# A change to a kernel

A Trainium2 kernel in Tile for eight cores. Each change is traced through the code before it is run; then its result is given, and at the end why.

## The inputs

From the reference program:

~~~python
kernel_name = 'mk_adaln_d1_jaxref_r8_d2fa8e'
~~~

The reference program's inputs, by name, type and shape, before any split over the cores:

~~~text
L0_attn_x: bfloat16 [2, 512, 256]
L0_attn_w_qkv: bfloat16 [256, 768]
L0_attn_w_o: bfloat16 [256, 256]
L0_attn_dw1: bfloat16 [256, 1, 4, 128]
L0_attn_qkw: bfloat16 [1, 4, 128, 4, 16]
L0_attn_dd_w: bfloat16 [256, 1, 64]
L0_ffn_router_w: bfloat16 [256, 8]
L0_ffn_gate_w: bfloat16 [8, 256, 256]
L0_ffn_up_w: bfloat16 [8, 256, 256]
L0_ffn_down_w: bfloat16 [8, 256, 256]
L0_ffn_shared_gate_w: bfloat16 [256, 256]
L0_ffn_shared_up_w: bfloat16 [256, 256]
L0_ffn_shared_down_w: bfloat16 [256, 256]
L0_c: bfloat16 [2, 256]
L0_wmod: bfloat16 [256, 1536]
~~~

## The kernel

This version passes the check below.

~~~python
import numpy as np
from concourse import mybir, bass
from concourse.libnrt import PhysicalAddress, get_dma_mask_from_physical, logical_to_physical_core_id
F32 = mybir.dt.float32
F16 = mybir.dt.float16
BF = mybir.dt.bfloat16
U32 = mybir.dt.uint32
ACTF = mybir.ActivationFunctionType
ALU = mybir.AluOpType
AX = mybir.AxisListType
POOL = mybir.EngineType.Pool
NODE = 128
def input_shard_spec():
    return {"L0_attn_x": ("core_a", ("core_b", "hbm"), None), "L0_c": ("core_a", None)}
def peers(arm):
    base = (arm.logical - arm.logical % 8) % NODE
    return arm.logical % 8, [
        logical_to_physical_core_id(base + r, arm.node_id_4, trn_type="TRN2") for r in range(8)
    ]
def send(src_phys, dst_phys, mask, src, dst, sem):
    legal = get_dma_mask_from_physical(src_phys, dst_phys)
    mask &= legal
    pa = PhysicalAddress.from_phys(dst_phys)
    return bass.RemoteDMATransfer(
        dma_engine_mask=mask, srcs=[src], dsts=[bass.Dst(dst, rid=pa.rid, pnc=pa.pnc, write_sem=sem)]
    )
def bc(ap, axis, n):
    u = ap.unsqueeze(axis)
    shape = list(u.shape)
    shape[axis] = n
    return u.to_broadcast(shape)
def kernel(tc, ins, outs):
    nc = tc.nc
    with (
        tc.sbuf_pool(name="sb", bufs=1) as sb,
        tc.sbuf_pool(name="wk", bufs=2) as wk,
        tc.sbuf_pool(name="wk4", bufs=4) as wk4,
        tc.psum_pool(name="ps", bufs=1) as ps,
    ):
        got = [
            sb.tile([128, 4, 768], F16, name="rq"),
            sb.tile([128, 4, 128], F16, name="rA"),
            sb.tile([128, 4, 128], F16, name="rB"),
            sb.tile([128, 4, 256], F16, name="ro"),
            sb.tile([128, 3, 256], BF, name="fin0"),
            sb.tile([128, 4, 256], BF, name="fin1"),
        ]
        zz = sb.tile([128, 512], F16, name="zz")
        ones = sb.tile([128, 128], F32, name="ones")
        nc.gpsimd.memset(ones[:], 1.0)
        nc.vector.memset(got[4][:], 0.0)
        nc.vector.memset(got[5][:, 0:2, :], 0.0)
        nc.gpsimd.memset(got[5][:, 2:4, :], 0.0)
        nc.vector.memset(zz[:], 0.0)
        with tc.collective(replica_groups=[list(range(8))], shared_outs=[t[:] for t in got], sems=6) as cc:
            with tc.manual_schedule():
                body(tc, nc, cc, ins, outs, sb, wk, wk4, ps, got, zz, ones)
def body(tc, nc, cc, ins, outs, sb, wk, wk4, ps, got, zz, ones):
    pe, dve, act, pool, sp = nc.tensor, nc.vector, nc.scalar, nc.gpsimd, nc.sync
    rq, rA, rB, ro, *fin = got
    x, c = ins["L0_attn_x"], ins["L0_c"]
    psL = lambda: ps.tile([128, 512], F32, tag="L", bufs=3, name="psL")
    psU = lambda: ps.tile([128, 512], F32, tag="U", bufs=2, name="psU")
    psO = lambda: ps.tile([128, 512], F32, tag="O", bufs=2, name="psO")
    psM = lambda: ps.tile([128, 512], F32, tag="M", bufs=1, name="psM")
    xt = sb.tile([128, 256], BF, name="xt")
    cT = sb.tile([128, 2], BF, name="cT")
    wmod = sb.tile([128, 2, 1536], BF, name="wmod")
    dw1 = sb.tile([128, 2, 512], BF, name="dw1")
    wqkv = sb.tile([128, 2, 768], BF, name="wqkv")
    qkw = sb.tile([128, 4, 64], BF, name="qkw")
    ddw = sb.tile([128, 2, 64], BF, name="ddw")
    wo = sb.tile([128, 2, 256], BF, name="wo")
    rw = sb.tile([128, 2, 8], BF, name="rw")
    wmv = ins["L0_wmod"][:, :].rearrange("(k p) f -> p k f", p=128)
    sp.dma_start(out=xt[:], in_=x[0])
    with nc.allow_non_contiguous_dma(reason="tiny"):
        act.dma_start(out=cT[:], in_=c[0].rearrange("(k p) -> p k", p=128))
    sp.dma_start(out=wmod[:, :, 0:512], in_=wmv[:, :, 0:512])
    wqv = ins["L0_attn_w_qkv"][:, :].rearrange("(k p) f -> p k f", p=128)
    act.dma_start(out=wqkv[:, :, 0:512], in_=wqv[:, :, 0:512])
    sp.dma_start(out=dw1[:], in_=ins["L0_attn_dw1"][:, :, :, :].rearrange("(k p) g c f -> p k (g c f)", p=128))
    with nc.allow_non_contiguous_dma(reason="small rows"):
        sp.dma_start(out=wqkv[:, :, 512:768], in_=wqv[:, :, 512:768])
        sp.dma_start(out=qkw[:], in_=ins["L0_attn_qkw"][0].rearrange("c k i n -> k c (i n)"))
        sp.dma_start(out=ddw[:], in_=ins["L0_attn_dd_w"][:, 0, :].rearrange("(k p) m -> p k m", p=128))
        sp.dma_start(out=rw[:], in_=ins["L0_ffn_router_w"][:, :].rearrange("(k p) f -> p k f", p=128))
    sp.dma_start(out=wo[:], in_=ins["L0_attn_w_o"][:, :].rearrange("(k p) f -> p k f", p=128))
    sp.dma_start(out=wmod[:, :, 512:1536], in_=wmv[:, :, 512:1536])
    def warm(n, cols=512):
        t = psM()
        for _ in range(n):
            pe.matmul(t[:, 0:cols], lhsT=zz[:, 0:128], rhs=zz[:, 0:cols], start=True, stop=True)
    warm(6)
    mhalf = sb.tile([128, 4], F32, name="mhalf")
    id32 = sb.tile([128, 128], F32, name="id32")
    idf = sb.tile([128, 128], F16, name="idf")
    idb = sb.tile([128, 128], BF, name="idb")
    cm = sb.tile([128, 512], BF, name="cm")
    iot = sb.tile([128, 8], U32, name="iot")
    onef = sb.tile([128, 128], F16, name="onef")
    scr = sb.tile([128, 1], F32, name="scr")
    Sel = sb.tile([128, 8, 128], F16, name="Sel")
    eps = sb.tile([128, 1], F32, name="eps")
    pool.memset(mhalf[:], -0.5)
    pool.memset(eps[:], 1e-5)
    sel = dict(pattern=[[-1, 128]], base=0, channel_multiplier=1)
    pool.affine_select(out=id32[:], in_=ones[:], compare_op=ALU.is_equal, fill=0.0, **sel)
    act.activation(scr[:], ones[:, 0:1], ACTF.Gelu_apprx_tanh)
    pool.memset(cm[:], 0.0)
    pool.affine_select(out=cm[:, 384:512], in_=cm[:, 384:512], compare_op=ALU.is_ge, fill=-1.0e30, **sel)
    pool.iota(iot[:], pattern=[[1, 8]], base=0, channel_multiplier=0, allow_small_or_imprecise_dtypes=True)
    pool.memset(onef[:], 1.0)
    sq = sb.tile([128, 4, 2, 17], F32, name="sq")
    pool.memset(sq[:, :, :, 16:17], 16e-6)
    dve.tensor_copy(idf[:], id32[:])
    dve.tensor_copy(idb[:], id32[:])
    dve.tensor_copy(Sel[:].rearrange("p a (h n) -> p a h n", n=16), bc(idf[:].rearrange("p (n a) -> p a n", n=16), 2, 8))
    def ln_stats(src, nm):
        st = sb.tile([128, 6], F32, name=nm + "st")
        mv = sb.tile([128, 2], F32, name=nm + "mv")
        rs = sb.tile([128, 1], F32, name=nm + "rs")
        dve.bn_stats(st[:], src)
        dve.bn_aggr(mv[:], st[:])
        dve.tensor_scalar(rs[:], mv[:, 1:2], 1e-5, None, ALU.add)
        pool.tensor_tensor(rs[:], rs[:], mhalf[:, 0:1], ALU.pow)
        return mv, rs
    mv1, rs1 = ln_stats(xt[:], "a")
    th = sb.tile([128, 2], F32, name="th")
    ch = sb.tile([128, 2], F32, name="ch")
    s32 = sb.tile([128, 2], F32, name="s32")
    r1 = sb.tile([128, 2], F32, name="r1")
    sp3 = sb.tile([128, 2, 3], BF, name="sp3")
    act.activation(th[:], cT[:], ACTF.Tanh, scale=0.5)
    dve.tensor_scalar(ch[:], cT[:], 0.5, None, ALU.mult)
    dve.scalar_tensor_tensor(s32[:], th[:], 1.0, ch[:], ALU.add, ALU.mult)
    dve.tensor_copy(sp3[:, :, 0], s32[:])
    xn = sb.tile([128, 256], F32, name="xn")
    dve.tensor_sub(sp3[:, :, 1], s32[:], sp3[:, :, 0])
    dve.tensor_scalar(xn[:], xt[:], mv1[:, 0:1], rs1[:], ALU.subtract, ALU.mult)
    dve.tensor_sub(r1[:], s32[:], sp3[:, :, 0])
    dve.tensor_sub(sp3[:, :, 2], r1[:], sp3[:, :, 1])
    modc = sb.tile([128, 12], F32, name="modc")
    pm = psU()
    for blk in range(4):
        for k in range(2):
            pe.matmul(pm[:, blk * 2 : blk * 2 + 2], lhsT=wmod[:, k, blk * 128 : blk * 128 + 128], rhs=sp3[:, k, 0:2],
                      start=k == 0, stop=k == 1)
    ptk = [psL(), psL()]
    for k in range(2):
        pe.transpose(ptk[k][:, 0:128], xn[:, k * 128 : (k + 1) * 128], id32[:])
    dve.tensor_reduce(modc[:, 0:4], pm[:, 0:8].rearrange("p (a b) -> p a b", b=2), AX.X, ALU.add)
    dve.tensor_scalar(modc[:, 2:4], modc[:, 2:4], 1.0, None, ALU.add)
    sa, ca, sb2, cb = modc[:, 0:2], modc[:, 2:4], modc[:, 6:8], modc[:, 8:10]
    wqk = sb.tile([128, 2, 2, 256], BF, name="wqk")
    def reorder(eng, a, k):
        eng.tensor_copy(wqk[:, k, a, :].rearrange("p (h n) -> p h n", n=16),
                        wqkv[:, k, a * 256 : a * 256 + 256].rearrange("p (n h) -> p h n", h=16))
    reorder(pool, 0, 1)
    ddm = sb.tile([128, 512], F16, name="ddm")
    reorder(dve, 0, 0)
    hT = sb.tile([128, 2, 128], F16, name="hT")
    act.activation(hT[:, 0, :], ptk[0][:, 0:128], ACTF.Identity, bias=sa[:, 0:1], scale=ca[:, 0:1])
    dve.tensor_scalar(hT[:, 1, :], ptk[1][:, 0:128], ca[:, 1:2], sa[:, 1:2], ALU.mult, ALU.add)
    reorder(pool, 1, 1)
    pool.memset(ddm[:], 0.0)
    reorder(dve, 1, 0)
    warm(2)
    dwh = sb.tile([128, 4, 128], F16, name="dwh")
    wd = [psU(), psU()]
    pqk = [psO(), psO()]
    def proj(which):
        for j in range(2):
            for k in range(2):
                pe.matmul(pqk[which][:, j * 128 : (j + 1) * 128], lhsT=wqk[:, k, which, 128 * j : 128 * j + 128],
                          rhs=hT[:, k, :], start=k == 0, stop=k == 1)
    def hidden(a, pt):
        for ci in range(2):
            c0 = (2 * a + ci) * 128
            for k in range(2):
                pe.matmul(pt[:, ci * 128 : (ci + 1) * 128], lhsT=dw1[:, k, c0 : c0 + 128], rhs=hT[:, k, :],
                          start=k == 0, stop=k == 1)
    def dyn(a):
        for ci in (2 * a, 2 * a + 1):
            c0 = ci % 2 * 64
            if a == 0:
                pe.matmul(wd[a][:, c0 : c0 + 64], lhsT=dwh[:, ci, :], rhs=qkw[:, ci, :], start=True, stop=True)
            else:
                for i in range(2):
                    pe.matmul(wd[a][:, c0 + i * 16 : c0 + i * 16 + 16], lhsT=dwh[:, ci, :],
                              rhs=qkw[:, ci, i * 16 : i * 16 + 16].rearrange("p (m g) -> p g m", g=4),
                              start=True, stop=True)
                pe.matmul(wd[a][:, c0 + 32 : c0 + 64], lhsT=dwh[:, ci, :], rhs=qkw[:, ci, 32:64], start=True, stop=True)
    pv, ph0, ph1 = psL(), psL(), psL()
    w1 = sb.tile([128, 4, 2, 16], F32, name="w1")
    w2 = sb.tile([128, 4, 2, 16], F32, name="w2")
    W = [w[:, 0:128].rearrange("p (c i n) -> p c i n", i=4, n=16) for w in wd]
    dd = sb.tile([128, 2, 2, 16], F32, name="dd")
    pay = sb.tile([128, 768], F16, name="pay")
    pdd = psM()
    proj(0)
    dve.tensor_scalar(pay[:, 0:256], pqk[0][:, 0:256], 0.25, None, ALU.mult)
    hidden(0, ph0)
    act.activation(dwh[:, 0:2, :].rearrange("p a t -> p (a t)"), ph0[:, 0:256], ACTF.Gelu_apprx_tanh)
    proj(1)
    dve.tensor_copy(pay[:, 256:512], pqk[1][:, 0:256])
    for k in range(2):
        pe.matmul(pv[:, 0:256], lhsT=hT[:, k, :], rhs=wqkv[:, k, 512:768].rearrange("p (n h) -> p h n", h=16),
                  start=k == 0, stop=k == 1)
    act.copy(pay[:, 512:768], pv[:, 0:256])
    hidden(1, ph1)
    dyn(0)
    act.activation(w2[:, 0:2], W[0][:, :, 2:4, :], ACTF.Copy, scale=4.0)
    act.activation(dwh[:, 2:4, :].rearrange("p a t -> p (a t)"), ph1[:, 0:256], ACTF.Gelu_apprx_tanh)
    for k in range(2):
        pe.matmul(pdd[:, 0:64], lhsT=hT[:, k, :], rhs=ddw[:, k, :], start=k == 0, stop=k == 1)
    act.activation(dd[:].rearrange("p a b m -> p (a b m)"), pdd[:, 0:64], ACTF.Tanh)
    act.activation(ddm[:, 0:496:33], dd[:, 0, 0, :], ACTF.Copy, bias=1.0)
    act.copy(ddm[:, 16:512:33], dd[:, 0, 1, :])
    act.activation(dd[:, 1, 0, :], dd[:, 1, 0, :], ACTF.Copy, bias=1.0)
    dyn(1)
    act.activation(w2[:, 2:4], W[1][:, :, 2:4, :], ACTF.Copy, scale=4.0)
    warm(9)
    def exchange(i, src, to=(0, 1, 2, 3)):
        for arm in tc.SwitchCoreId([POOL], n=4 * NODE):
            me, phys = peers(arm)
            gg, b = me % 4, me // 4
            w = 16 // len(to)
            cc.remote_dma_fused([
                send(phys[me], phys[b * 4 + j], ((1 << w) - 1) << (w * n), src(j), got[i][:, gg, :], cc.sems[i].sem)
                for n, j in enumerate(to)
            ])
    Am0 = sb.tile([128, 512], F16, name="Am0")
    Am = sb.tile([128, 4, 2, 64], F16, name="Am")
    ss = sb.tile([128, 4, 2], F32, name="ss")
    rr = sb.tile([128, 4, 2], F32, name="rr")
    pr = [[sb.tile([128, 2, 16, 16], F32, name=f"pr{a}{i}") for i in range(2)] for a in range(2)]
    tt = [sb.tile([128, 2, 260], F32, name=f"tt{a}") for a in range(2)]
    def squares(a):
        cs = slice(2 * a, 2 * a + 2)
        dve.tensor_copy(w1[:, cs], W[a][:, :, 0:2, :])
        dve.tensor_mul(sq[:, cs, :, 0:16], w1[:, cs], w1[:, cs])
    def sums(a):
        cs = slice(2 * a, 2 * a + 2)
        dve.tensor_reduce(ss[:, cs], sq[:, cs], AX.X, ALU.add)
    def rpow(a, i=None):
        cs = slice(2 * a, 2 * a + 2)
        if i is None:
            pool.tensor_tensor(rr[:, cs], ss[:, cs], mhalf[:].rearrange("p (a b) -> p a b", a=2), ALU.pow)
        else:
            pool.tensor_tensor(rr[:, cs, i], ss[:, cs, i], mhalf[:, 0:2], ALU.pow)
    def outer(a, i):
        cs = slice(2 * a, 2 * a + 2)
        u1, u2 = w1[:, cs, i, :], w2[:, cs, i, :]
        o_, i_ = (u2, u1) if a == 0 else (u1, u2)
        dve.tensor_mul(pr[a][i][:], bc(o_, 3, 16), bc(i_, 2, 16))
    def mix1(a):
        for ci in range(2):
            act.activation(tt[a][:, ci, 0:256], pr[a][1][:, ci].rearrange("p m n -> p (m n)"), ACTF.Copy,
                           scale=rr[:, 2 * a + ci, 1:2])
            if a == 1:
                dg = tt[a][:, ci, :].rearrange("p (g x) -> p g x", g=4)[:, :, 0:61:20]
                pool.tensor_add(dg, dg, dd[:, a, ci].rearrange("p (m g) -> p g m", g=4))
    def mix0(a):
        for ci in range(2):
            if a == 0:
                out = Am0[:].rearrange("p (n c g) -> p c g n", c=2, g=16)[:, ci]
                shape = lambda t: t.rearrange("p (g n) -> p g n", g=16)
            else:
                out = Am[:, :, ci, :]
                shape = lambda t: t.rearrange("p (g f) -> p g f", g=4)
            dve.scalar_tensor_tensor(out, shape(pr[a][0][:, ci].rearrange("p m n -> p (m n)")), rr[:, 2 * a + ci, 0:1],
                                     shape(tt[a][:, ci, 0:256]), ALU.mult, ALU.add)
    exchange(0, lambda j: pay[:])
    squares(0)
    sums(0)
    rpow(0, 1)
    rpow(0, 0)
    outer(0, 1)
    outer(0, 0)
    mix1(0)
    act.activation(scr[:], ones[:, 0:1], ACTF.Exp)
    pa = [psL(), psL()]
    for j in range(4):
        pe.matmul(pa[j // 2][:, j % 2 * 128 : j % 2 * 128 + 128], lhsT=ddm[:, j:512:4],
                  rhs=idf[:], start=j % 2 == 0, stop=False)
    squares(1)
    mix0(0)
    sums(1)
    rpow(1)
    outer(1, 1)
    AT = sb.tile([128, 4, 128], F16, name="AT")
    for j in range(4):
        pe.matmul(pa[j // 2][:, j % 2 * 128 : j % 2 * 128 + 128], lhsT=Am0[:, j:512:4],
                  rhs=idf[:], start=False, stop=j % 2 == 1)
    pm = psO()
    for blk in range(4, 12):
        for k in range(2):
            pe.matmul(pm[:, blk * 3 : blk * 3 + 3], lhsT=wmod[:, k, blk * 128 : blk * 128 + 128],
                      rhs=sp3[:, k, :], start=k == 0, stop=k == 1)
    warm(5)
    for h in range(2):
        (act.copy, dve.tensor_copy)[h](AT[:, 2 * h : 2 * h + 2].rearrange("p j t -> p (j t)"), pa[h][:, 0:256])
    exchange(1, lambda j: AT[:, j, :])
    mix1(1)
    outer(1, 0)
    dve.tensor_reduce(modc[:, 4:12], pm[:, 12:36].rearrange("p (a b) -> p a b", b=3), AX.X, ALU.add)
    mix0(1)
    dve.tensor_scalar(modc[:, 8:10], modc[:, 8:10], 1.0, None, ALU.add)
    exchange(2, lambda j: Am[:, j].rearrange("p c f -> p (c f)"))
    cc.wait_inc(cc.sems[0], 16, acquire=[rq[:]])
    cc.wait_inc(cc.sems[1], 16, acquire=[rA[:]])
    qT = lambda r, j: rq[:, r, j * 128 : (j + 1) * 128]
    kT = lambda r, j: rq[:, r, 256 + j * 128 : 384 + j * 128]
    kT_ = lambda n, j: rq[:, 0:n, 256 + j * 128 : 384 + j * 128]
    vv = lambda r: rq[:, r, 512:768]
    kx = sb.tile([128, 2, 4, 512], F16, name="kx")
    qx = [sb.tile([128, 2, 4, 128], F16, name=f"qx{r}") for r in range(4)]
    vx = [sb.tile([128, 4, 256], F16, name=f"vx{r}") for r in range(4)]
    op = sb.tile([128, 4, 256], F16, name="op")
    ats = {}
    spread = nc.dram_tensor("spread", [2, 128, 128], F16)
    sp.dma_start(out=spread[:, :, :].rearrange("r p t -> p r t"), in_=rA[:, 0:4:3, :])
    at3 = sb.tile([128, 8, 128], F16, name="at3")
    at0 = sb.tile([128, 2, 128], F16, name="at0")
    sp.dma_start(out=at3[:].rearrange("p a t -> p (a t)"),
                 in_=bc(spread[1].rearrange("(n a) t -> n (a t)", n=16), 0, 8))
    sp.dma_start(out=at0[:].rearrange("p a t -> p (a t)"),
                 in_=bc(spread[0].rearrange("(n a) t -> n (a t)", n=16)[:, 256:512], 0, 8))
    ats[3, 0], ats[3, 1], ats[0, 0, 1] = at3[:, 0:4, :], at3[:, 4:8, :], at0
    def selp(r, ci, ps_=psM, on_dve=False):
        pa = ps_()
        for m in range(4):
            pe.matmul(pa[:, m * 128 : (m + 1) * 128], lhsT=Sel[:, ci * 4 + m, :], rhs=rA[:, r, :],
                      start=True, stop=True)
        at = wk4.tile([128, 4, 128], F16, name="at")
        (dve.tensor_copy if on_dve else act.copy)(at[:].rearrange("p m t -> p (m t)"), pa[:])
        ats[r, ci] = at
    def mult(r, ci, eng1=dve):
        src, dst = ((qT, qx[r][:, :, :, :]), (kT, kx[:, :, :, r * 128 : (r + 1) * 128]))[ci]
        for j in range(2):
            (eng1 if j else dve).tensor_mul(dst[:, j], bc(src(r, j), 1, 4), ats[r, ci][:])
    def buildv(r, n, eng):
        eng.tensor_mul(
            vx[r][:, n, :].rearrange("p (h m) -> p h m", m=16),
            vv(r).rearrange("p (h m) -> p h m", m=16), bc(rB[:, r, 64 + n * 16 : 80 + n * 16], 1, 16))
    def selh(r, ci, h, ps_, on_dve=False):
        pa = ps_()
        for m in range(2):
            pe.matmul(pa[:, m * 128 : (m + 1) * 128], lhsT=Sel[:, ci * 4 + 2 * h + m, :], rhs=rA[:, r, :],
                      start=True, stop=True)
        at = sb.tile([128, 2, 128], F16, tag="ah", bufs=8, name="ah")
        (dve.tensor_copy if on_dve else act.copy)(at[:].rearrange("p m t -> p (m t)"), pa[:, 0:256])
        ats[r, ci, h] = at
    def multh(r, ci, h, split=False):
        hs = slice(2 * h, 2 * h + 2)
        dst = (qx[r][:, :, hs, :], kx[:, :, hs, r * 128 : (r + 1) * 128])[ci]
        src = rq[:, r, ci * 256 : ci * 256 + 256].rearrange("p (j t) -> p j t", j=2)
        at = ats[r, ci, h]
        for eng, js in ((dve, slice(0, 1)), (pool, slice(1, 2))) if split else ((dve, slice(0, 2)),):
            n = js.stop - js.start
            eng.tensor_mul(dst[:, js], bc(src[:, js], 2, 2), bc(at[:], 1, n))
    class Item:
        pass
    plan = [(0, (0, 1), 0), (1, (0, 1), 1), (1, (2, 3), 1)] + [(2, (n,), 2) for n in range(4)]
    plan += [(3, (n,), 3) for n in range(4)] + [(0, (2, 3), 4)]
    part0 = sb.tile([128, 256], F16, name="part0")
    items = []
    for i, (r, hs_, g) in enumerate(plan):
        t = Item()
        t.r, t.hs, t.g, t.na = r, hs_, g, len(hs_)
        t.ext, t.nb, t.w = (r + 1) * 128, r + 1, (r + 1) * 128 * len(hs_)
        t.first = i == 0 or plan[i - 1][2] != g
        t.last = i == len(plan) - 1 or plan[i + 1][2] != g
        items.append(t)
    def logits(t, parts=(0, 1)):
        if 0 in parts:
            t.pl = psL()
        for a, n in enumerate(t.hs):
            c0 = a * t.ext
            for j in range(2) if 0 in parts else ():
                pe.matmul(t.pl[:, c0 : c0 + t.ext], lhsT=qx[t.r][:, j, n, :], rhs=kT_(t.nb, j), start=j == 0, stop=False)
            for j in range(2) if 1 in parts else ():
                pe.matmul(t.pl[:, c0 : c0 + t.ext], lhsT=qT(t.r, j), rhs=kx[:, j, n, 0 : t.ext], start=False, stop=j == 1)
        t.ng = wk4.tile([128, 2], F32, name="ng")
        t.su = wk4.tile([128, 2], F32, name="su")
        t.P = wk4.tile([128, 512], F16, name="P")
    def rowmax(t):
        t.ml = wk4.tile([128, 512], F32, name="ml")
        for a in range(t.na):
            cs = slice(a * t.ext, (a + 1) * t.ext)
            dve.tensor_tensor_reduce(t.ml[:, cs], t.pl[:, cs], cm[:, 512 - t.ext : 512], -1.0, 3.0e38, ALU.add, ALU.min,
                                     t.ng[:, a : a + 1])
    def expo(t):
        for a in range(t.na):
            cs = slice(a * t.ext, (a + 1) * t.ext)
            act.activation(t.P[:, cs], t.ml[:, cs], ACTF.Exp, bias=t.ng[:, a : a + 1], scale=-1.0,
                           accum_out=t.su[:, a : a + 1])
    def diag(t):
        ri = wk4.tile([128, 2], F32, name="ri")
        dve.reciprocal(ri[:, 0 : t.na], t.su[:, 0 : t.na])
        t.dg = wk4.tile([128, 2, 128], F16, name="dg")
        pool.affine_select(out=t.dg[:, 0 : t.na, :], in_=bc(ri[:, 0 : t.na], 2, 128), compare_op=ALU.is_equal,
                           fill=0.0, pattern=[[0, t.na], [-1, 128]], base=0, channel_multiplier=1)
    def transp(t):
        pp = psM()
        for a in range(t.na):
            for b in range(t.nb):
                bs = slice(a * t.ext + b * 128, a * t.ext + (b + 1) * 128)
                pe.matmul(pp[:, bs], lhsT=t.P[:, bs], rhs=t.dg[:, a, :], start=True, stop=True)
        t.PT = wk4.tile([128, 512], F16, name="PT")
        act.copy(t.PT[:, 0 : t.w], pp[:, 0 : t.w])
    def pv_(t, parts=(0, 1)):
        if 0 in parts:
            t.pu = psU()
        if 1 in parts:
            t.o = psO()[:, 0:256] if t.first else items[items.index(t) - 1].o
            if t.g == 4:
                pe.matmul(t.o, lhsT=idf[:], rhs=part0[:], start=True, stop=False)
        for a, n in enumerate(t.hs):
            for b in range(t.nb):
                bs = slice(a * t.ext + b * 128, a * t.ext + (b + 1) * 128)
                if 0 in parts:
                    pe.matmul(t.pu[:, a * 256 : a * 256 + 256], lhsT=t.PT[:, bs], rhs=vv(b), start=b == 0,
                              stop=b == t.nb - 1)
                for j in range(2) if 1 in parts else ():
                    js = slice(j * 128, (j + 1) * 128)
                    pe.matmul(t.o[:, js], lhsT=vx[b][:, n, js], rhs=t.PT[:, bs],
                              start=t.first and a == 0 and b == 0 and j == 0 and t.g != 4, stop=False)
    def zmul(t):
        t.Z = wk4.tile([128, 2, 256], F16, name="Z")
        n0 = t.hs[0]
        for h in ((slice(0, 1), slice(1, 2)) if t.g == 4 else (slice(0, t.na),)):
            n = h.stop - h.start
            dve.tensor_mul(
                t.Z[:, h, :].rearrange("p a (h m) -> p a h m", m=16),
                t.pu[:, h.start * 256 : h.stop * 256].rearrange("p (a h m) -> p a h m", a=n, m=16),
                bc(rB[:, t.r, (n0 + h.start) * 16 : (n0 + h.stop) * 16].rearrange("p (a m) -> p a m", m=16), 2, 16))
        t.zs = [t.Z[:, a, :] for a in range(t.na)]
        if not t.first:
            t.zs = items[items.index(t) - 1].zs + t.zs
        while t.g != 4 and len(t.zs) > 1:
            zs = wk4.tile([128, 256], F16, name="zs")
            dve.tensor_add(zs[:], t.zs[0], t.zs[1])
            t.zs = [zs[:]] + t.zs[2:]
    def zadd(t):
        if not t.last:
            return
        for i, z in enumerate(t.zs):
            for j in range(2):
                js = slice(j * 128, (j + 1) * 128)
                pe.matmul(t.o[:, js], lhsT=z[:, js], rhs=idf[:], start=False, stop=i == len(t.zs) - 1 and j == 1)
        act.copy(part0[:] if t.g == 0 else op[:, t.r, :], t.o)
    gate = sb.tile([128, 2, 2], F32, name="gate")
    gt = sb.tile([128, 2, 2], F32, name="gt")
    wor = sb.tile([128, 2, 256], F16, name="wor")
    woT = sb.tile([128, 2, 256], F16, name="woT")
    gab = sb.tile([128, 256], F32, name="gab")
    rgab = sb.tile([128, 256], F32, name="rgab")
    dgb = sb.tile([128, 2, 128], F16, name="dgb")
    dgr = sb.tile([128, 2, 128], F16, name="dgr")
    rgb = sb.tile([128, 2], F32, name="rgb")
    ga, gb = gate[:, 0, :], gate[:, 1, :]
    def side1():
        raw = modc[:].rearrange("p (a b) -> p a b", a=2)[:, :, 4:6]
        pool.tensor_scalar(gt[:], raw, 0.0, 0.5, ALU.is_ge, ALU.mult)
        pool.tensor_scalar(gate[:], raw, 0.25, None, ALU.max)
        pool.tensor_tensor(gt[:], gt[:], gate[:], ALU.add)
        pool.tensor_scalar(gate[:], raw, -0.25, -0.25, ALU.min, ALU.add)
        pool.tensor_tensor(gate[:], gt[:], gate[:], ALU.add)
    def scale_wo():
        for k in range(2):
            act.activation(wor[:, k, :].rearrange("p (h n) -> p h n", n=16),
                           wo[:, k, :].rearrange("p (n h) -> p h n", h=16), ACTF.Copy, scale=ga[:, k : k + 1])
    def side2():
        dve.reciprocal(rgb[:], gb)
        for k in range(2):
            pool.affine_select(out=dgb[:, k, :], in_=gb[:, k : k + 1].to_broadcast([128, 128]),
                               compare_op=ALU.is_equal, fill=0.0, **sel)
            pool.affine_select(out=dgr[:, k, :], in_=rgb[:, k : k + 1].to_broadcast([128, 128]),
                               compare_op=ALU.is_equal, fill=0.0, **sel)
    def side3():
        pw = psL()
        for j in range(2):
            for k in range(2):
                pe.matmul(pw[:, j * 256 + k * 128 : j * 256 + (k + 1) * 128], lhsT=wor[:, k, 128 * j : 128 * j + 128],
                          rhs=idf[:], start=True, stop=True)
        act.copy(woT[:].rearrange("p a b -> p (a b)"), pw[:])
    def side4():
        pg = psL()
        for k in range(2):
            pe.matmul(pg[:, k * 128 : (k + 1) * 128], lhsT=onef[:], rhs=dgb[:, k, :], start=True, stop=True)
        act.copy(gab[:], pg[:, 0:256])
        pr_ = psL()
        for k in range(2):
            pe.matmul(pr_[:, k * 128 : (k + 1) * 128], lhsT=onef[:], rhs=dgr[:, k, :], start=True, stop=True)
        act.copy(rgab[:], pr_[:, 0:256])
    def front(t):
        logits(t)
        rowmax(t)
        expo(t)
    vq = [(0, 0), (0, 1), (1, 0), (1, 1), (1, 2), (1, 3), (0, 2), (0, 3)] + [(r, n) for r in (2, 3) for n in range(4)]
    def vchunk(k):
        for _ in range(k):
            if vq:
                r, n = vq.pop(0)
                buildv(r, n, pool)
    I = items
    N = len(items)
    selh(0, 0, 0, psU)
    selh(0, 1, 0, psO, on_dve=True)
    selh(1, 0, 0, psU)
    selh(1, 1, 0, psO)
    selh(0, 1, 1, psM)
    selh(1, 0, 1, psL)
    selh(1, 1, 1, psL)
    selp(2, 0, psU)
    multh(0, 0, 0)
    multh(0, 1, 0, True)
    logits(I[0])
    multh(1, 0, 0)
    multh(1, 1, 0, True)
    multh(0, 1, 1)
    rowmax(I[0])
    expo(I[0])
    logits(I[1])
    cc.wait_inc(cc.sems[2], 16, acquire=[rB[:]])
    multh(1, 0, 1)
    vchunk(2)
    selp(2, 1, psO)
    multh(1, 1, 1)
    diag(I[0])
    rowmax(I[1])
    logits(I[2])
    expo(I[1])
    transp(I[0])
    mult(2, 0)
    logits(I[3], (0,))
    pv_(I[0])
    vchunk(2)
    rowmax(I[2])
    diag(I[1])
    expo(I[2])
    transp(I[1])
    mult(2, 1)
    logits(I[3], (1,))
    zmul(I[0])
    vchunk(2)
    diag(I[2])
    rowmax(I[3])
    expo(I[3])
    extra = {
        1: [lambda: mult(3, 0)],
        2: [lambda: mult(3, 1)],
        3: [side1],
        4: [lambda: multh(0, 0, 1)],
        5: [scale_wo],
        7: [side2],
        10: [lambda: exchange(3, lambda j: op[:, j, :], (1, 2))],
    }
    wgu = sb.tile([128, 9, 2, 2, 256], BF, name="wgu")
    wdn = sb.tile([128, 9, 2, 256], BF, name="wdn")
    pool.tensor_copy(wgu[0:1, :, :, :, 0], rA[0:1, 0, 0:36].rearrange("p (a b c) -> p a b c", a=9, b=2))
    pool.tensor_copy(wdn[0:1, :, :, 0], rA[0:1, 0, 0:18].rearrange("p (a b) -> p a b", a=9))
    for j, nm in enumerate(("gate", "up")):
        for k in range(2):
            sp.dma_start(
                out=wgu[:, 0:8, k, j, :],
                in_=ins[f"L0_ffn_{nm}_w"][:, k * 128 : (k + 1) * 128, :].rearrange("e p f -> p e f"),
            )
        sp.dma_start(
            out=wgu[:, 8, :, j, :], in_=ins[f"L0_ffn_shared_{nm}_w"][:, :].rearrange("(k p) f -> p k f", p=128)
        )
    for k in range(2):
        sp.dma_start(
            out=wdn[:, 0:8, k, :],
            in_=ins["L0_ffn_down_w"][:, k * 128 : (k + 1) * 128, :].rearrange("e p f -> p e f"),
        )
    sp.dma_start(out=wdn[:, 8, :, :], in_=ins["L0_ffn_shared_down_w"][:, :].rearrange("(k p) f -> p k f", p=128))
    for i in range(1, N):
        t = I[i]
        if i + 2 < N:
            diag(I[i + 2])
        vchunk(2)
        if i >= 2:
            zmul(I[i - 1])
        if i + 3 < N:
            logits(I[i + 3])
            if i >= 2:
                zadd(I[i - 2])
            rowmax(I[i + 3])
        if i + 1 < N:
            transp(I[i + 1])
        if i + 3 < N:
            expo(I[i + 3])
        if i < N - 2:
            pv_(t)
            if i + 4 >= N:
                zadd(I[i - 1])
        elif i == N - 2:
            pv_(t, (0,))
            zadd(I[i - 1])
        for f in extra.get(i, []):
            f()
    pv_(I[-1], (0,))
    zmul(I[-1])
    for t in I[-2:]:
        pv_(t, (1,))
        zadd(t)
    exchange(3, lambda j: op[:, j, :], (0, 3))
    cc.wait_inc(cc.sems[3], 32, acquire=[ro[:]])
    side3()
    side4()
    act.activation(scr[:], ones[:, 0:1], ACTF.Sqrt)
    py = [psU(), psU()]
    for h in range(2):
        hs = slice(128 * h, 128 * h + 128)
        pe.matmul(py[h][:, 0:128], lhsT=idb[:], rhs=xt[:, hs], start=True, stop=False)
    for h in range(2):
        hs = slice(128 * h, 128 * h + 128)
        for s_ in range(4):
            for j in range(2):
                pe.matmul(py[h][:, 0:128], lhsT=ro[:, s_, j * 128 : (j + 1) * 128], rhs=woT[:, j, hs], start=False,
                          stop=s_ == 3 and j == 1)
    warm(3)
    x2 = sb.tile([128, 256], F32, name="x2")
    x2g = sb.tile([128, 256], F16, name="x2g")
    xc = sb.tile([128, 256], F16, name="xc")
    st2 = sb.tile([128, 2, 6], F32, name="st2")
    mv2 = sb.tile([128, 2], F32, name="mv2")
    rs2 = sb.tile([128, 1], F32, name="rs2")
    drs = sb.tile([128, 128], F16, name="drs")
    for h in range(2):
        dve.bn_stats(st2[:, h, :], py[h][:, 0:128])
    dve.bn_aggr(mv2[:], st2[:].rearrange("p a b -> p (a b)"))
    act.activation(rs2[:], mv2[:, 1:2], ACTF.Sqrt, bias=eps[:], scale=1.0)
    nm2 = sb.tile([128, 1], F32, name="nm2")
    dve.tensor_scalar(nm2[:], mv2[:, 0:1], -1.0, None, ALU.mult)
    dve.tensor_scalar(xc[:, 0:128], py[0][:, 0:128], mv2[:, 0:1], None, ALU.subtract)
    act.activation(xc[:, 128:256], py[1][:, 0:128], ACTF.Identity, bias=nm2[:], scale=1.0)
    dve.reciprocal(rs2[:], rs2[:])
    dve.tensor_scalar(drs[:], idf[:], rs2[:], None, ALU.mult)
    for h in range(2):
        act.copy(x2[:, 128 * h : 128 * h + 128], py[h][:, 0:128])
    pool.tensor_mul(x2g[:], x2[:], rgab[:])
    h2T = sb.tile([128, 2, 128], F16, name="h2T")
    ptk = [psL(), psL()]
    for k in range(2):
        pe.matmul(ptk[k][:, 0:128], lhsT=xc[:, k * 128 : (k + 1) * 128], rhs=drs[:], start=True, stop=True)
    act.activation(h2T[:, 0, :], ptk[0][:, 0:128], ACTF.Identity, bias=sb2[:, 0:1], scale=cb[:, 0:1])
    act.activation(scr[:], ones[:, 0:1], ACTF.Tanh)
    dve.tensor_scalar(h2T[:, 1, :], ptk[1][:, 0:128], cb[:, 1:2], sb2[:, 1:2], ALU.mult, ALU.add)
    warm(1)
    plg = psL()
    for k in range(2):
        pe.matmul(plg[:, 0:8], lhsT=h2T[:, k, :], rhs=rw[:, k, :], start=k == 0, stop=k == 1)
    psh = psO()
    for j in range(2):
        for h in range(2):
            for k in range(2):
                pe.matmul(psh[:, (2 * j + h) * 128 : (2 * j + h + 1) * 128], lhsT=wgu[:, 8, k, j, h * 128 : (h + 1) * 128],
                          rhs=h2T[:, k, :], start=j == h == k == 0, stop=j == h == k == 1)
    mx = sb.tile([128, 8], F32, name="mx")
    ix = sb.tile([128, 8], U32, name="ix")
    oh = sb.tile([128, 8], F16, name="oh")
    sc = sb.tile([128, 1], F32, name="sc")
    sg = sb.tile([128, 1], F16, name="sg")
    dve.max(mx[:], plg[:, 0:8])
    act.activation(sc[:], mx[:, 0:1], ACTF.Tanh, scale=0.5)
    dve.max_index(ix[:], mx[:], plg[:, 0:8])
    dve.tensor_tensor(oh[:], iot[:], ix[:, 0:1].to_broadcast([128, 8]), ALU.is_equal)
    mb = sb.tile([128, 8, 128], F16, name="mb")
    hxe = sb.tile([128, 8, 2, 128], F16, name="hxe")
    pmk = [psL(), psL(), psM(), psL()]
    for q in range(4):
        for e in range(2):
            pe.matmul(pmk[q][:, e * 128 : (e + 1) * 128],
                      lhsT=oh[:, 2 * q + e : 2 * q + e + 1].to_broadcast([128, 128]), rhs=idf[:], start=True, stop=True)
    tsh = sb.tile([128, 256], F32, name="tsh")
    shT = sb.tile([128, 2, 128], F16, name="shT")
    sgb = sb.tile([128, 128], F32, name="sgb")
    sg2 = sb.tile([128, 128], F32, name="sg2")
    flat = lambda t: t[:].rearrange("p a b -> p (a b)")
    for k in range(2):
        dve.tensor_mul(hxe[:, 0:2, k, :], bc(h2T[:, k, :], 1, 2), pmk[0][:, 0:256].rearrange("p (e t) -> p e t", e=2))
    dve.tensor_scalar(sg[:], sc[:], 0.5, 0.5, ALU.mult, ALU.add)
    for q in (1, 2, 3, 0):
        es = slice(2 * q, 2 * q + 2)
        act.copy(mb[:, es, :].rearrange("p e t -> p (e t)"), pmk[q][:, 0:256])
        for k in range(2) if q else ():
            dve.tensor_mul(hxe[:, es, k, :], bc(h2T[:, k, :], 1, 2), mb[:, es, :])
    act.activation(tsh[:], psh[:, 0:256], ACTF.Tanh, scale=0.5)
    dve.scalar_tensor_tensor(tsh[:], tsh[:], 1.0, psh[:, 0:256], ALU.add, ALU.mult)
    dve.scalar_tensor_tensor(flat(shT), tsh[:], 0.5, psh[:, 256:512], ALU.mult, ALU.mult)
    def ffn_in(pt, j, hs, qs):
        for q in qs:
            for k in range(2):
                for e in (2 * q, 2 * q + 1):
                    for h in hs:
                        pe.matmul(pt[h][:, h * 128 : h * 128 + 128], lhsT=wgu[:, e, k, j, h * 128 : (h + 1) * 128],
                                  rhs=hxe[:, e, k, :], start=e == 0 and k == 0 and (h == 0 or pt[0] is not pt[1]),
                                  stop=e == 7 and k == 1 and h == hs[-1])
    gsc = sb.tile([128, 2, 128], F32, name="gsc")
    gs2 = sb.tile([128, 2, 128], F32, name="gs2")
    tse = sb.tile([128, 2, 128], F32, name="tse")
    hse = sb.tile([128, 2, 128], F16, name="hse")
    hxd = sb.tile([128, 2, 8, 128], F16, name="hxd")
    pgt = psU()
    ffn_in([pgt, pgt], 0, (0, 1), (0, 1))
    pss = psM()
    pe.matmul(pss[:, 0:128], lhsT=sg[:, 0:1].to_broadcast([128, 128]), rhs=idf[:], start=True, stop=True)
    act.copy(sgb[:], pss[:, 0:128])
    act.activation(sg2[:], pss[:, 0:128], ACTF.Square, scale=0.5**0.5)
    ffn_in([pgt, pgt], 0, (0, 1), (2, 3))
    for h in range(2):
        hs = slice(h * 128, (h + 1) * 128)
        dve.tensor_mul(gsc[:, h, :], pgt[:, hs], sgb[:])
        act.activation(tse[:, h, :], gsc[:, h, :], ACTF.Tanh, scale=0.5)
        dve.tensor_mul(gs2[:, h, :], pgt[:, hs], sg2[:])
    pup = [psU(), psL()]
    ffn_in(pup, 1, (0,), range(4))
    pf = [psO(), psM()]
    cols = [slice(0, 128), slice(128, 256)]
    for f, cs in zip(pf, cols):
        pe.matmul(f[:, 0:128], lhsT=idf[:], rhs=x2g[:, cs], start=True, stop=False)
        for k in range(2):
            pe.matmul(f[:, 0:128], lhsT=shT[:, k, :], rhs=wdn[:, 8, k, cs], start=False, stop=False)
    ffn_in(pup, 1, (1,), range(4))
    for h in range(2):
        dve.scalar_tensor_tensor(gs2[:, h, :], tse[:, h, :], 1.0, gs2[:, h, :], ALU.add, ALU.mult)
    for h in range(2):
        hs = slice(h * 128, (h + 1) * 128)
        dve.tensor_mul(hse[:, h, :], gs2[:, h, :], pup[h][:, hs])
        for es in (slice(0, 4), slice(4, 8)):
            dve.tensor_mul(hxd[:, h, es, :], bc(hse[:, h, :], 1, 4), mb[:, es, :])
    for k in range(2):
        for f, cs in zip(pf, cols):
            for e in range(8):
                pe.matmul(f[:, 0:128], lhsT=hxd[:, k, e, :], rhs=wdn[:, e, k, cs], start=False, stop=e == 7 and k == 1)
    y = sb.tile([128, 256], BF, name="y")
    for f, cs in zip(pf, cols):
        dve.tensor_mul(y[:, cs], f[:, 0:128], gab[:, cs])
    res = lambda lo, n: outs[0][:, :, :].flatten_outer_dims()[lo * 128 : (lo + n) * 128].rearrange("(r p) d -> p r d", p=128)
    sp.dma_start(out=res(0, 1)[:, 0, :], in_=y[:])
    for arm in tc.SwitchCoreId([POOL], n=4 * NODE):
        me, phys = peers(arm)
        if me == 0:
            cc.wait_inc(cc.sems[4], 48, acquire=[fin[0][:]])
            cc.wait_inc(cc.sems[5], 32, acquire=[fin[1][:]])
        else:
            b = me // 4
            dst = fin[b][:, me - (1, 4)[b], :]
            cc.remote_dma_fused([send(phys[me], phys[0], 0xFFFF, y[:], dst, cc.sems[4 + b].sem)])
    sp.dma_start(out=res(1, 3), in_=fin[0][:])
    act.dma_start(out=res(4, 4), in_=fin[1][:])
~~~

## The check

Each version is built for the chip and then run in the instruction-level simulator with its race detector on. The run must end, and the outputs must be finite and agree with the reference within bounds. A version can fail by a data race, a semaphore race, a deadlock, NaN or inf, wrong values, a read of memory that it has not written, or a refusal by the build. The simulator fills memory that was never written with NaN and refuses most reads of bytes that still belong to an earlier tile. Tile gives a tile its slot at its first write; tiles of one tag take their slots in the order in which the code first writes them, while other ready work may be reordered; a deadlock over slots is found when the kernel is built.

## Change 1, to the kernel above

~~~diff
--- before.py
+++ after.py
@@ -42,15 +42,14 @@
             sb.tile([128, 4, 128], F16, name="rA"),
             sb.tile([128, 4, 128], F16, name="rB"),
             sb.tile([128, 4, 256], F16, name="ro"),
-            sb.tile([128, 3, 256], BF, name="fin0"),
-            sb.tile([128, 4, 256], BF, name="fin1"),
+            sb.tile([128, 4, 256], BF, name="fin0"),
+            sb.tile([128, 3, 256], BF, name="fin1"),
         ]
         zz = sb.tile([128, 512], F16, name="zz")
         ones = sb.tile([128, 128], F32, name="ones")
         nc.gpsimd.memset(ones[:], 1.0)
         nc.vector.memset(got[4][:], 0.0)
-        nc.vector.memset(got[5][:, 0:2, :], 0.0)
-        nc.gpsimd.memset(got[5][:, 2:4, :], 0.0)
+        nc.gpsimd.memset(got[5][:], 0.0)
         nc.vector.memset(zz[:], 0.0)
         with tc.collective(replica_groups=[list(range(8))], shared_outs=[t[:] for t in got], sems=6) as cc:
             with tc.manual_schedule():
@@ -746,10 +745,12 @@
         me, phys = peers(arm)
         if me == 0:
             cc.wait_inc(cc.sems[4], 48, acquire=[fin[0][:]])
-            cc.wait_inc(cc.sems[5], 32, acquire=[fin[1][:]])
+            cc.wait_inc(cc.sems[5], 40, acquire=[fin[1][:]])
         else:
-            b = me // 4
-            dst = fin[b][:, me - (1, 4)[b], :]
-            cc.remote_dma_fused([send(phys[me], phys[0], 0xFFFF, y[:], dst, cc.sems[4 + b].sem)])
-    sp.dma_start(out=res(1, 3), in_=fin[0][:])
-    act.dma_start(out=res(4, 4), in_=fin[1][:])
+            late = me in (3, 4, 7)
+            dst = fin[late][:, ((3, 4, 7) if late else (1, 2, 5, 6)).index(me), :]
+            cc.remote_dma_fused([send(phys[me], phys[0], 0xFFFF, y[:], dst, cc.sems[4 + late].sem)])
+    sp.dma_start(out=res(1, 2), in_=fin[0][:, 0:2, :])
+    sp.dma_start(out=res(5, 2), in_=fin[0][:, 2:4, :])
+    sp.dma_start(out=res(3, 2), in_=fin[1][:, 0:2, :])
+    act.dma_start(out=res(7, 1), in_=fin[1][:, 2:3, :])
~~~

### Trace

1. The hunks, in order.
 - Hunk 1 swaps the shapes of the two landing tiles: `fin0` becomes `[128, 4, 256]` BF and `fin1` becomes `[128, 3, 256]` BF, both in pool `sb`, in the same `got` positions 4 and 5.
 - Still in hunk 1, the two half memsets of `got[5]` become one, `nc.gpsimd.memset(got[5][:], 0.0)`; `got[4]` keeps its vector memset.
 - Hunk 2 changes the wait on `cc.sems[5]` from 32 to 40; the wait on `cc.sems[4]` stays at 48.
 - Hunk 2 also regroups the senders: cores 1, 2, 5, 6 go to `fin[0]` with `sems[4]`, and cores 3, 4, 7 go to `fin[1]` with `sems[5]`.
 - The two final stores become four, with new row ranges and slices.

2. Space and shapes. Per partition, `fin0` grows from 3*256*2 = 1536 to 2048 bytes and `fin1` shrinks from 2048 to 1536. The sum is 3584 bytes both before and after. No other `sb` tile moves in size.

3. Are all bytes of both tiles written before they are read on cores 1 to 7, which receive nothing here but still run the stores? `nc.vector.memset(got[4][:], 0.0)` covers the whole four-slot tile, and `nc.gpsimd.memset(got[5][:], 0.0)` covers the whole three-slot tile. GpSimd may write SBUF, and the operand is plain bf16. Both memsets come before `tc.collective` opens with `shared_outs=[t[:] for t in got]`, as before. The removed vector half of `got[5]` takes no wait with it in the printed text. No NaN source appears here.

4. Slot arithmetic of the senders, by hand. `late = me in (3, 4, 7)` is a Python bool, which indexes as 0 or 1.
 - me=1: late False, `(1, 2, 5, 6).index(1)` = 0, so `fin[0][:, 0, :]`, `sems[4]`.
 - me=2: slot 1; me=5: slot 2; me=6: slot 3, all in `fin[0]` with `sems[4]`.
 - me=3: late True, slot 0 of `fin[1]`, `sems[5]`; me=4: slot 1; me=7: slot 2, same semaphore.
 The largest indices are 3 in a 4-slot tile and 2 in a 3-slot tile. No two senders share a slot, and each destination is 256 bf16 columns, matching `y`.

5. Do the stores put each slot in its core's rows? `res(lo, n)` takes rows lo*128 to (lo+n)*128.
 - `res(1, 2)` from `fin[0][:, 0:2, :]`: cores 1, 2.
 - `res(5, 2)` from `fin[0][:, 2:4, :]`: cores 5, 6.
 - `res(3, 2)` from `fin[1][:, 0:2, :]`: cores 3, 4.
 - `res(7, 1)` from `fin[1][:, 2:3, :]`: core 7, both sides `[128, 1, 256]`.
 With `res(0, 1)` from `y`, rows 0 to 7 are covered once each. The DRAM ranges are disjoint, so the four stores need no order among themselves. Their sources are the acquired tiles.

6. Now the counts. What does each sender add? `send` takes 0xFFFF and does `mask &= legal`, so a sender's contribution depends on which engines are legal between its core and core 0. The body of `get_dma_mask_from_physical` is not printed, so the numbers must come from the passing code.
 - Within a group, `exchange` gives each of four destinations `((1 << 4) - 1) << (4 * n)`, four engines, and the wait is 16 = 4 senders * 4. So the increment is one per engine in the mask.
 - With `to=(1, 2)` or `(0, 3)`, w = 8, and the wait on `sems[3]` is 32 = 4 senders * 8. That agrees.
 The Trainium skill's DMA page describes completion as engines that finish independently and each post +1, with only the full count meaning that all data landed. That is the same accounting as the exchanges show.

7. Contributions to core 0 from the old waits. The old `sems[4]` had senders 1, 2, 3 and a wait of 48. With at most 16 engines each, 48 forces 16 from each of the three. The old `sems[5]` had senders 4, 5, 6, 7 and a wait of 32, so those four together add 32, which is 8 each when the cross-group mask halves the engines evenly.

 Could the old 32 be an under-count of larger arrivals? Then core 0 could pass the wait and store `fin[1]` while a remote write was still landing, which is an access the race detector would report. The old version passes, so 32 is the full total.

8. New arrivals.
 - `sems[4]`: cores 1, 2, 5, 6 give 16 + 16 + 8 + 8 = 48. The wait is 48, met exactly, and only when all four have landed.
 - `sems[5]`: cores 3, 4, 7 give 16 + 8 + 8 = 32. The wait is `cc.wait_inc(cc.sems[5], 40, ...)`. It falls short by 8.

9. Does the shortfall depend on the even split of 8 each? Let a4 to a7 be the cross-group contributions, with sum 32. `sems[4]` receives 32 + a5 + a6 and `sems[5]` receives 16 + a4 + a7. All arrivals on both semaphores total 48 + 32 = 80. The two waits ask for 48 + 40 = 88. No division of 32 among the four cores meets both; one of the waits stays unmet whatever the split.

10. Could anything else raise `sems[5]`? `exchange` uses indices 0 to 3 only: `exchange(0`, `exchange(1`, `exchange(2`, and `exchange(3` twice. The last `SwitchCoreId` block is the sole user of indices 4 and 5, and each sender runs its one arm once. Nothing adds the missing 8.

11. Consequence on core 0. The Pool engine runs the `me == 0` arm, passes 48 on `sems[4]`, then stands at the wait for 40 with the semaphore at 32. The stores of `fin[1]` need the acquire and never issue. Cores 1 to 7 finish their sends, but core 0 never ends.

12. Weighing. The tile sizes, memsets, slots, DRAM rows and the 48 all close. The 40 on `sems[5]` cannot be met by any schedule, since its senders supply 32 and even the combined budget of 80 is below 88. No race or wrong value is met earlier, because the count on `sems[4]` is exact and `fin[1]` is never stored on core 0. The forecast is a hang of core 0 at the second final wait.

Verdict before the run: it deadlocks (chance of passing: 3 in 100).

### Result

The version deadlocked.

~~~text
concourse.bass_interp.DeadlockException: Deadlock detected!
 Core 0 deadlocked waiting for Sem96 (barrier_Pool_Activation_PE_DVE_SP_gather), sem=2 is_ge 4 in instruction I-9502
 Core 0 deadlocked waiting for Sem106 (collective_5_88), sem=32 is_ge 40 in instruction I-16070
~~~

## Trying a fix

Step 8 found it: Sem106 (`collective_5_88`) is `cc.sems[5]`, stopped at 32 against the 40 the change announces. Cores 3, 4 and 7 supply 16 + 8 + 8. The announced count must be 32; the regrouping and the 48 on `cc.sems[4]` can stay.

~~~diff
--- before.py
+++ after.py
@@ -746,5 +746,5 @@
         if me == 0:
             cc.wait_inc(cc.sems[4], 48, acquire=[fin[0][:]])
-            cc.wait_inc(cc.sems[5], 40, acquire=[fin[1][:]])
+            cc.wait_inc(cc.sems[5], 32, acquire=[fin[1][:]])
         else:
             late = me in (3, 4, 7)
~~~

The run itself read 32 on the semaphore, so a count of 32 is reached and is the full total, leaving no late write to race with the stores of `fin[1]`. The old total of 32 over cores 4 to 7 then leaves 16 for cores 5 and 6, which closes the 48. Slots and rows match core by core. The small risk is a fault in the new stores that the deadlock hid. Chance of passing: 95 in 100.

The patched version passed the check.

The run confirms that 32 on `cc.sems[5]` and 48 on `cc.sems[4]` fit the regrouped senders; the patched version was not run on a chip. It confirms only sums: "16 + 8 + 8" gives cores 4 and 7 an even split, while the run bears out 16 for the two together. The patch cures the fault and gives up nothing of the change: the regrouping and the new stores stay.

## Why change 1 failed

A wait may not ask for more than its senders add, and here it should ask for all of it. That rule comes from the arithmetic of the code and the tools' settled meaning of the count. Before the change the senders of `cc.sems[5]`, cores 4 to 7, added exactly the 32 that the wait named. A chip would hang too (not run): the Trainium skill's page on debugging hangs lists unsatisfiable semaphore waits as a cause.

The trace in hindsight. The forecast was right, and steps 8 and 9 decided it.

Step 11 is false where it says "The Pool engine runs the `me == 0` arm, passes 48 on `sems[4]`, then stands at the wait for 40". `cc.wait_inc` executes nothing by default and holds no engine; the later SP and Activation stores that read `fin[1]` carry the wait.

Step 7's "8 each" rested on the unprinted `get_dma_mask_from_physical`, as an even split. The reported 32 fits it, being 16 from core 3 plus 16 from cores 4 and 7 together, but does not prove it, and step 9 did not need it. The pass of the patched version, with 48 and 32, supports the regrouping, the slots and the stores. No second fault showed.

To carry over. When senders are regrouped between semaphores, add up what each sender's engine mask contributes, which here differs within and across groups, and compare each sum with its wait; the total over both waits is a quick test.
